# A change to a kernel

A Trainium2 kernel in raw Bass. Each change is traced through the code before it is run; then its result is given, and at the end why.

## The inputs

From the reference program:

~~~python
kernel_name = 'mk_perceiver_d2_seqx_r8_3d9806'
~~~

The reference program's inputs, by name, type and shape:

~~~text
x: float32 [32, 32, 128]
ctx_1024: float32 [32, 257, 128]
L0_attn_Wk: float32 [128, 128]
L0_attn_Wv: float32 [128, 128]
L0_attn_Wr: float32 [128, 128]
L0_attn_Wo: float32 [128, 128]
L0_attn_time_decay: float32 [128]
L0_attn_time_first: float32 [128]
L0_attn_time_mix_key: float32 [128]
L0_attn_time_mix_value: float32 [128]
L0_attn_time_mix_receptance: float32 [128]
L0_ffn_shared_up: float32 [512, 128]
L0_ffn_shared_gate: float32 [512, 128]
L0_ffn_shared_down: float32 [128, 512]
L0_ffn_routed_up: float32 [7, 512, 128]
L0_ffn_routed_gate: float32 [7, 512, 128]
L0_ffn_routed_down: float32 [7, 128, 512]
L0_ffn_router_w: float32 [7, 128]
L1_xattn_w1: float32 [128, 512]
L1_xattn_b1: float32 [512]
L1_xattn_w2: float32 [512, 128]
L1_xattn_b2: float32 [128]
L1_xattn_g1: float32 [128]
L1_xattn_beta1: float32 [128]
L1_xattn_g2: float32 [128]
L1_xattn_beta2: float32 [128]
L1_xattn_g3: float32 [128]
L1_xattn_beta3: float32 [128]
L1_attn_Wq: float32 [128, 128]
L1_attn_bq: float32 [128]
L1_attn_Wk: float32 [128, 128]
L1_attn_bk: float32 [128]
L1_attn_Wv: float32 [128, 128]
L1_attn_bv: float32 [128]
L1_attn_Wo: float32 [128, 128]
L1_attn_bo: float32 [128]
L1_attn_Whel: float32 [16, 64, 8]
L1_attn_bhel: float32 [16, 64]
L1_ffn_gate: float32 [128, 16]
L1_ffn_W1: float32 [16, 128, 256]
L1_ffn_b1: float32 [16, 256]
L1_ffn_W2: float32 [16, 256, 128]
L1_ffn_b2: float32 [16, 128]
~~~

## The kernel

This version passes the check below. Parts that the changes do not touch are left out, as marked.

~~~python
import math
from contextlib import ExitStack
import concourse.bass as bass
from concourse import mybir
F32 = mybir.dt.float32
F32R = mybir.dt.float32r
BF16 = mybir.dt.bfloat16
I32 = mybir.dt.int32
ALU = mybir.AluOpType
ACT = mybir.ActivationFunctionType
AX = mybir.AxisListType
P = 128
NSEQ, T, D = 32, 32, 128
NT = NSEQ * T // P
HT = NT // 2
HN = HT * P
SPT = P // T
SPH = SPT * HT
S = 257
EPS = 1e-5
NE0, FF0, TOP0 = 8, 512, 2
# ... lines 22 to 46 left out
def build(nc, d):
    with ExitStack() as ctx:
# ... lines 49 to 54 left out
        bank = [turn[k][:, :] for k in range(2)] + [pair[k][:, j, :] for k in range(3) for j in range(2)]
# ... lines 56 to 62 left out
        zerob = sb("zerob", [P, P], BF16)
        cq, ck = sb("cq", [P, 1]), sb("ck", [P, 1])
        X = sb("X", [P, NT, D])
# ... lines 66 to 85 left out
        yTh, yTl = sb("yTh", [P, NT * P], F32R), sb("yTl", [P, NT * P], F32R)
# ... lines 87 to 89 left out
        g3b = sb("g3b", [P, NT * P], BF16)
        wraw = sb("wraw", [P, W0C])
        wh = [sb(f"wh{k}", [P, W0C], F32R) for k in range(2)]
        wl = [sb(f"wl{k}", [P, W0C], F32R) for k in range(2)]
        xch = [sb(f"xch{k}", [P, HN], F32R) for k in range(2)]
        xcl = [sb(f"xcl{k}", [P, HN], F32R) for k in range(2)]
        ph = [sb(f"ph{k}", [P, HN], F32R) for k in range(2)]
        pl = [sb(f"pl{k}", [P, HN], F32R) for k in range(2)]
# ... lines 98 to 101 left out
        def mcol(name, k=0, n=None):
            a, w = MAT_AT[name]
            return mat[:, a + k:a + k + (w if n is None else n)]
# ... lines 105 to 108 left out
        def half(buf, h):
            return buf[:, h * HT:(h + 1) * HT, :].rearrange("p t h -> p (t h)")
        def yt(h):
            return YT[:, h * HN:(h + 1) * HN]
        def blk(ap, i):
            return ap[:, i * P:(i + 1) * P]
# ... lines 115 to 124 left out
        rw = lambda h: rexp(h, 0)
# ... lines 126 to 132 left out
        aslot = lambda k: arena[:, k * HN:(k + 1) * HN]
        rot = lambda n: aslot(n % 8)
        dot_q, dot_k = (lambda u: aslot(8 + u % 2)), (lambda u, k: aslot(10 + 2 * k + u % 2))
        rslot = lambda k: arena_r[:, k * HN:(k + 1) * HN]
# ... lines 137 to 142 left out
        vb_at = [Y2b[:, 0:HN], wraw[:, 0:HN], arena[:, 30 * HN:31 * HN], arena[:, 31 * HN:32 * HN],
                 Y2b[:, HN:2 * HN], wraw[:, HN:2 * HN], wraw[:, 2 * HN:3 * HN], slot(17)]
        vb = lambda t: vb_at[t]
        bias_at, ones = [ph[0], ph[1], pl[0]], pl[1]
        def hel_bias(k):
            r, c = (0, k) if k < 12 else (32, k - 12)
            return blk(bias_at[c // 4], c % 4), ones[:, 8 * r:8 * r + 256]
        def own_banks(rows):
            return pair[2][rows, :, :].rearrange("p j (i k t) -> p j i k t", i=2, k=2)[:, :, :, :, rows]
        def own_scores(u, p, rows):
            return sx(u)[rows, :].rearrange("p (i j k t) -> p j i k t", i=4, j=2, k=2)[:, :, 2 * p:2 * p + 2]
# ... lines 154 to 166 left out
        y_hi, y_lo = sem("y_hi"), sem("y_lo")
        c_scores, c_max, c_probs, c_key, c_ptr, c_pT, c_out, c_x = (
            sem("c_" + n) for n in ("scores", "max", "probs", "key", "ptr", "pT", "out", "x"))
        k_turned, k_seq, k_spread, k_key = (sem("k_" + n) for n in ("turned", "seq", "spread", "key"))
        r_decay = sem("r_decay")
        r_omt, r_w, r_kvr, r_er, r_arg, r_relu, r_exp, r_rw, r_out = (
# ... lines 173 to 179 stand in the diff
        h_e, h_eh, h_ec, h_hel, h_sq, h_n2, h_inv, h_norm, h_d, h_dq, h_dk, h_v, h_vb = (
            sem("h_" + n) for n in ("e", "eh", "ec", "hel", "sq", "n2", "inv", "norm", "d", "dq", "dk", "v", "vb"))
        h_s, h_sxa, h_sxd, h_sub, h_exp, h_sum, h_et, h_ets, h_pv, h_o, h_out, h_x = (
            sem("h_" + n) for n in ("s", "sxa", "sxd", "sub", "exp", "sum", "et", "ets", "pv", "o", "out", "x"))
        moe = [{n: sem(f"moe{k}_{n}") for n in (
            "wload", "whi", "wsplit", "gbc", "xcm", "xch", "xcp", "gate", "mm", "act", "mul", "hi", "prod", "down",
            "copied", "back", "x")} for k in range(2)]
        stored = sem("stored")
# ... lines 188 to 194 stand in the diff
        FREE0 = {"mul": 2, "prod": 4, "down": 2, "xcm": 2, "mm": 2 * NF0, "act": 1}
        FREE1 = {"mul": 2 * NF1, "prod": 4, "down": 4, "act": 4}
        SUMMED = [[len(s) * (n - 1) + at + 1 + free["down"] for at in last]
                  for s, n, last, free in ((STEPS0, NE0 // 2, LAST0, FREE0), (STEPS1, NE1 // 4, LAST1, FREE1))]
        WC = FF0
# ... lines 200 to 207 stand in the diff
            eng.nop(nofuse=True)
        block = ctx.enter_context(nc.Block())
        @block.sync
        def _(sp):
            xv = d["x"].rearrange("(t p) h -> p t h", p=P)
            sp.dma_start(X[:, :, :], xv).then_inc(x_loaded, 16)
            sp.dma_start(con[:, :], d["con"]).then_inc(con_loaded, 16)
            sp.dma_start(zlast[:, :], d["zlast"].rearrange("s t h -> s (t h)")).then_inc(zl_loaded, 16)
            for t in range(NT):
                sp.dma_start(zT[:, SPT * t:SPT * t + SPT, :], d["zT"][t]).then_inc(zT_loaded[t], 16)
                sp.dma_start(z[:, SPT * t:SPT * t + SPT, :, :], d["z"][t]).then_inc(z_loaded[t], 16)
# ... lines 219 to 224 stand in the diff
            for k, (w, cols, n) in enumerate(((d["w0"], W0C, NE0), (d["w1"], W1C, NE1 // 2))):
                m = moe[k]
                if k == 1:
# ... lines 228 to 234 stand in the diff
                        .then_inc(m["wload"], 16)
            ov = d["out"].rearrange("(t p) h -> p t h", p=P)
            for h in range(2):
                sp.wait_ge(moe[1]["x"], h + 1)
                sp.dma_start(ov[:, h * HT:(h + 1) * HT, :], X[:, h * HT:(h + 1) * HT, :]).then_inc(stored, 16)
            sp.wait_ge(stored, 32)
        @block.tensor
        def _(pe):
            turns = [0]
            def turn4(src):
# ... lines 245 to 249 left out
                for i in range(HT):
                    last = pe.transpose(blk(bank[n % 2], i), src(i), ident)
                last.then_inc(tr_done, 1)
                return n + 1
            def mm3(out, ah, al, bh, bl, start, stop):
                pe.matmul(out, ah, bh, start=start, stop=False)
                pe.matmul(out, ah, bl, start=False, stop=False)
                return pe.matmul(out, al, bh, start=False, stop=stop)
            def cross(call, between=None):
                def scores(t):
                    u = NT * call + t
# ... lines 261 to 268 left out
                def turn_probs(t):
                    u = NT * call + t
# ... lines 271 to 274 left out
                    for c in range(2):
                        last = pe.transpose(blk(b, c), blk(cprobs(t), c), ident)
                    last.then_inc(c_ptr, 1)
                def weigh(t):
                    u = NT * call + t
# ... lines 280 to 291 left out
                for t in range(NT + 1):
                    if t < NT:
                        turn_probs(t)
                    if between is not None:
# ... lines 296 to 300 left out
            def logits(name, ne, call, tiles):
                for t in tiles:
                    last = pe.matmul(LOGITS[call][:, t * NE1:t * NE1 + ne], blk(YT, t), mcol(name), start=True, stop=True)
                last.then_inc(m_logits, 1)
            def turn_gates(rows, call):
# ... lines 306 to 312 stand in the diff
                pe.wait_ge(m["copied"], h + 1)
                for i in range(HT):
                    last = pe.transpose(blk(BACK[h], i), blk(moe_copy(h), i), ident)
                last.then_inc(m["back"], 1)
# ... lines 317 to 369 stand in the diff
                def spread(i, q):
                    k, h, f = STEPS1[q % len(STEPS1)]
                    expert = 4 * i + q // (2 * NF1)
                    pe.wait_ge(m["mul"], len(STEPS1) * i + q - 2 * NF1 + NF1 + FREE1["mul"])
                    own_wait(pe)
                    pe.matmul(bank[h], selb[:, bass.ds(expert + (NE0 + 1), 1)].to_broadcast([P, P]),
                              g3b[:, h * HN:(h + 1) * HN], start=True, stop=True).then_inc(m["gbc"], 1)
                def up(i, q):
                    k, h, f = STEPS1[q % len(STEPS1)]
                    base = len(STEPS1) * i
                    cols = slice(h * HN, (h + 1) * HN)
                    if h == 0 and f == 0 and k % 2 == 0:
                        pe.wait_ge(m["wsplit"], WCH1 * (2 * i + q // (4 * NF1) + 1))
                    pe.wait_ge(m["act"], base + q - 3 + FREE1["act"])
                    a = slice((k % 2) * 2 * FF1 + f * P, (k % 2) * 2 * FF1 + (f + 1) * P)
                    mm3(UP1[q % 4], wh[k // 2][:, a], wl[k // 2][:, a], yTh[:, cols], yTl[:, cols], True, True)\
                        .then_inc(m["mm"], 1)
                def down(i, q, whole):
                    k, h, f = STEPS1[q]
                    pe.wait_ge(m["prod"], len(STEPS1) * i + q + 1 + FREE1["prod"])
                    c = slice((k % 2) * 2 * FF1 + FF1 + f * P, (k % 2) * 2 * FF1 + FF1 + (f + 1) * P)
                    mm3(acc[h], wh[k // 2][:, c], wl[k // 2][:, c], ph4[q % 4], pl4[q % 4], False, whole)\
                        .then_inc(m["down"], 1)
                pe.wait_ge(y_lo, 6)
                for q in range(3):
                    up(0, q)
                pe.wait_ge(m_shift, 2)
                for h in range(2):
                    pe.matmul(acc[h], zerob[:, :], g3b[:, h * HN:(h + 1) * HN], start=True, stop=False)
                turn_gates(3 * NE1, 1)
                for h in range(2):
                    pe.wait_ge(m_g3, 3 + h)
                    spread(0, 2 * h)
                for h in range(2):
                    pe.wait_ge(m_gf, h + 1)
                    pe.matmul(acc[h], mb2[:, :], g3f[:, h * HN:(h + 1) * HN], start=False, stop=False)
                def body(i, last):
                    for q in range(len(STEPS1)):
                        if not last or q + 3 < len(STEPS1):
                            if (q + 3) % NF1 == 0:
                                spread(i, q + 3)
                            up(i, q + 3)
                        down(i, q, last and q in LAST1)
                bodies(pe, NE1 // 4, body)
                for h in range(2):
                    turn_back(m, h)
            def spread_keys():
# ... lines 417 to 419 left out
                for h in range(2):
                    pe.matmul(bank[4 + h], seqT[:, :], zlast[:, h * HN:(h + 1) * HN], start=True, stop=True)\
# ... lines 422 to 442 left out
            mixed(1, 0)
            mixed(0, 2)
            pe.wait_ge(c_x, NT)
# ... lines 446 to 461 stand in the diff
                for i in range(HT):
                    y = blk(yt(h), i)
                    last = pe.matmul(blk(bank[2 + h], i), y, y, start=True, stop=True)
                last.then_inc(a_scores, 1)
            for h in range(2):
                n = turn4(lambda i: blk(sprob(h), i))
                pe.wait_ge(feat_ready, n)
                for i in range(HT):
                    last = pe.matmul(blk(bank[6 + h], i), blk(spT(h), i), Y[:, h * HT + i, :], start=True, stop=True)
# ... lines 471 to 480 left out
            for h in range(2):
# ... lines 482 to 484 left out
                for f in range(FFD // P):
# ... lines 486 to 490 left out
                    pe.matmul(bank[2 + u % 2], blk(mcol("dw1"), f), yt(h), start=True, stop=True).then_inc(f_h, 1)
                pe.wait_ge(f_relu, (h + 1) * (FFD // P))
                pe.wait_ge(c_pT, 2 * NT)
                for i in range(HT):
                    for f in range(FFD // P):
                        last = pe.matmul(blk(bank[4 + h], i), blk(hid(h), f * HT + i), blk(mcol("dw2"), f),
# ... lines 497 to 505 left out
            def dots(u, w):
                h, g = HEL[u]
                cols = slice(h * HN, (h + 1) * HN)
# ... lines 509 to 524 left out
                mm3(bank[w], blk(xch[w], g), blk(xcl[w], g), yTh[:, cols], yTl[:, cols], True, True).then_inc(h_d, 1)
            def rotate(u, w, j):
# ... lines 527 to 532 left out
                cols = slice((pr // 4) * 256, (pr // 4 + 1) * 256)
# ... lines 534 to 540 left out
            def score(u, p):
# ... lines 542 to 550 left out
                for i in range(2):
                    cols = slice((2 * p + i) * P, (2 * p + i + 1) * P)
                    for k in range(2):
                        for n, (a, b) in enumerate(((rot(4 * u + k), rot(4 * u + 2 + k)), (dot_q(u), dot_k(u, k)))):
                            for j in range(2):
                                rows = slice(64 * j, 64 * j + 64)
# ... lines 557 to 608 left out
            for u in range(len(HEL) + 2):
                if u % 4 == 0 and u < len(HEL):
                    pe.wait_ge(y_lo, 3 + u // 4)
# ... lines 612 to 631 left out
                if 2 <= u <= 5:
# ... lines 633 to 638 left out
                    else:
                        for t in (2 * (u - 4), 2 * (u - 4) + 1):
                            values(HT + t, blk(bank[0], t))
# ... lines 642 to 651 left out
            for h in range(2):
# ... lines 653 to 656 left out
                logits("gate", NE1, 1, range(h * HT, (h + 1) * HT))
            moe1()
        @block.scalar
        def _(act):
            count = {"turn": 0, "step": 0, "norm": 0}
            def step(ins):
                count["step"] += 1
                ins.then_inc(act_step, 1)
                act.wait_ge(act_step, count["step"])
            def copy_turned(dst):
# ... lines 667 to 669 left out
                act.activation(dst, bank[n % 2], ACT.Copy).then_inc(feat_ready, 1)
            def inverse_std(*halves):
                hs = slice(halves[0] * HT, (halves[-1] + 1) * HT)
                count["norm"] += 1
                act.wait_ge(n_var, count["norm"])
                step(act.activation(ry[:, hs], mv[:, hs, 1], ACT.Ln, bias=eps[:, :]))
                act.activation(ry[:, hs], ry[:, hs], ACT.Exp, scale=-0.5).then_inc(n_inv, 1)
            def round_turned(h):
# ... lines 678 to 683 stand in the diff
            act.wait_ge(eps_ready, 1)
            act.wait_ge(k_turned, 1)
            act.activation(seqT[:, :], bank[6][0:SPT, 0:P], ACT.Copy).then_inc(k_seq, 1)
            inverse_std(0, 1)
            act.preload_act_table(ACT.Gelu_apprx_tanh)
            for h in range(2):
                act.wait_ge(k_spread, h + 1)
                act.activation(half(zkey, h), bank[4 + h], ACT.Copy).then_inc(k_key, 1)
# ... lines 692 to 701 left out
            for g, (w, mix) in enumerate((("Wk", "tmk"), ("Wv", "tmv"), ("Wr", "tmr"))):
                act.activation(mix_w(0, g), mcol(w), ACT.Copy, scale=vcol(mix)).then_inc(r_w, 1)
                act.activation(mix_w(1, g), mcol(w), ACT.Copy, scale=omt[:, g:g + 1]).then_inc(r_w, 1)
# ... lines 705 to 710 stand in the diff
                act.wait_ge(r_relu, 2 * h + 1)
                act.activation(rexp(h, 0), rexp(h, 0), ACT.Relu, bias=step_bias[:, 0:1]).then_inc(r_relu, 1)
                act.activation(rexp(h, 1), rexp(h, 1), ACT.Exp, scale=-1.0).then_inc(r_exp, 1)
# ... lines 714 to 720 left out
                inverse_std(h)
                copy_turned(yt(h))
                round_turned(h)
# ... lines 724 to 748 stand in the diff
                    if 0 <= c < WCH0 and not (last and k == 1):
                        weights_hi(m, 2 * i + k + 1, (k + 1) % 2, c, 2 * NF0 * (2 * i + k) + FREE0["down"])
                    act.wait_ge(m["mul"], base + q + 1 + FREE0["mul"])
                    act.wait_ge(m["down"], base + q + FREE0["down"] - 1)
                    if last and q == len(STEPS0) - 1:
                        act.preload_act_table_set(LN_EXP)
                    act.activation(ph[q % 2][:, :], UP0[q % 4], ACT.Copy).then_inc(m["hi"], 1)
                    if last and q == len(STEPS0) - NF0:
                        copy_sum(m, 0)
# ... lines 758 to 768 stand in the diff
                copy_turned(yt(h))
            for h in range(2):
                act.wait_ge(a_masked, h + 1)
                for i in range(HT):
                    t = h * HT + i
                    last = act.activation(blk(sprob(h), i), blk(smask(h), i), ACT.Exp, bias=nmx[:, t:t + 1],
# ... lines 775 to 789 left out
            for h in range(2):
                copy_turned(yt(h))
                act.wait_ge(c_key, 2 * NT)
                for f in range(FFD // P):
                    u = h * (FFD // P) + f
                    act.wait_ge(f_h, u + 1)
                    act.activation(hid(h)[:, f * HN:(f + 1) * HN], bank[2 + u % 2], ACT.Relu,
# ... lines 797 to 799 left out
            def squares(m):
                if m >= 2:
                    act.wait_ge(h_n2, m - 1)
                for j in range(2):
                    n = 2 * m + j
                    act.wait_ge(h_hel, n + 1)
                    act.activation(sq(m)[:, j * HN:(j + 1) * HN], bank[2 + n % 4], ACT.Square).then_inc(h_sq, 1)
# ... lines 807 to 810 left out
            def extract(u, p):
# ... lines 812 to 814 left out
                for j in (2, 3):
                    rows = slice(T * j, T * j + T)
# ... lines 817 to 830 left out
            for u in range(len(HEL) + 2):
# ... lines 832 to 850 left out
                if u >= 2:
# ... lines 852 to 854 left out
                    act.activation(ets(u - 2), bank[0], ACT.Copy).then_inc(h_ets, 1)
# ... lines 856 to 874 left out
            act.sem_inc(m["act"], FREE1["act"])
# ... lines 876 to 880 left out
            def relu(i, q):
                base = len(STEPS1) * i
                m = moe[1]
                act.wait_ge(m["mm"], base + q + 1)
                act.wait_ge(m["mul"], base + q - 1 + FREE1["mul"])
# ... lines 886 to 890 left out
            def body1(i, last):
                m, base = moe[1], len(STEPS1) * i
                for q in range(len(STEPS1)):
                    act.wait_ge(m["mul"], base + q + 1 + FREE1["mul"])
                    act.wait_ge(m["down"], base + q - 3 + FREE1["down"])
                    act.activation(ph4[q % 4], UP1[q % 4], ACT.Copy).then_inc(m["hi"], 1)
# ... lines 897 to 900 left out
            for h in range(2):
                act.wait_ge(m_g3, 3 + h)
                c = slice(h * HN, (h + 1) * HN)
                act.activation(g3f[:, c], g3b[0:3 * NE1, c], ACT.Copy).then_inc(m_gf, 1)
            bodies(act, NE1 // 4, body1)
# ... lines 906 to 908 left out
        def _(pool):
            pool.memset(zerob[:, :], 0.0)
# ... lines 911 to 916 left out
            pool.memset(g3b[:, :], 0.0)
# ... lines 918 to 925 left out
            pool.sem_inc(const_ready, 1)
            def y_rest(h, n):
                pool.wait_ge(y_hi, n)
                c = slice(h * HN, (h + 1) * HN)
                pool.tensor_tensor(yTl[:, c], YT[:, c], yTh[:, c].bitcast(F32), ALU.subtract).then_inc(y_lo, 1)
            def weights_lo(m, nch, load, k):
                for c in range(nch):
                    cols = slice(c * WC, (c + 1) * WC)
                    pool.wait_ge(m["whi"], nch * load + c + 1)
                    pool.tensor_tensor(wl[k][:, cols], wraw[:, cols], wh[k][:, cols].bitcast(F32), ALU.subtract)\
                        .then_inc(m["wsplit"], 1)
            def pool_body0(i, last):
# ... lines 938 to 946 stand in the diff
            for b in bias_at:
                pool.memset(b[:, :].bitcast(F32), 0.0)
            pool.memset(ones[:, :].bitcast(F32), 0.0).then_inc(pool_step, 1)
# ... lines 950 to 953 left out
            parts = [(wh[0][:, :], wl[0][:, :], mcol("Whel", 0, W0C)),
                     (wh[1][:, 0:HN], wl[1][:, 0:HN], mcol("Whel", W0C, HN)),
                     (xch[0][:, :], xcl[0][:, :], mcol("WqD")), (xch[1][:, :], xcl[1][:, :], mcol("WkD"))]
# ... lines 957 to 962 left out
            def add_squares(m):
# ... lines 964 to 967 left out
                pool.tensor_tensor(n2(m).rearrange("p (j m) -> p j m", j=2), s4[:, :, 0], s4[:, :, 1], ALU.add)\
# ... lines 969 to 974 left out
            def split_pair(load, k, free):
                m = moe[1]
                pool.wait_ge(m["wload"], 16 * load + 16)
                if free is not None:
                    pool.wait_ge(m["down"], free)
                for c in range(WCH1):
                    cols = slice(c * WC, (c + 1) * WC)
                    own_wait(pool)
                    pool.tensor_copy(wh[k][:, cols], wraw[:, cols]).then_inc(m["whi"], 1)
                for c in range(WCH1):
                    cols = slice(c * WC, (c + 1) * WC)
                    pool.wait_ge(m["whi"], WCH1 * load + c + 1)
                    pool.tensor_tensor(wl[k][:, cols], wraw[:, cols], wh[k][:, cols].bitcast(F32), ALU.subtract)\
                        .then_inc(m["wsplit"], 1)
# ... lines 989 to 997 left out
        def _(dve):
            count = {"step": 0, "norm": 0}
            def step(ins):
                count["step"] += 1
                ins.then_inc(dve_step, 1)
                dve.wait_ge(dve_step, count["step"])
# ... lines 1004 to 1039 left out
            def cross(call, between=None):
                def top(t):
                    dve.wait_ge(c_scores, NT * call + t + 1)
# ... lines 1043 to 1045 left out
                def last_key(t):
# ... lines 1047 to 1051 left out
                    dve.scalar_tensor_tensor(v, zkey[:, t, :], weight, v, ALU.mult, ALU.add).then_inc(c_key, 1)
                def result(t):
                    dve.wait_ge(c_key, NT * call + t + 1)
                    dve.wait_ge(c_out, NT * call + t + 1)
                    o = bank[6 + t % 2]
                    if call == 0:
                        dve.tensor_tensor(X[:, t, :], o[:, 0:D], X[:, t, :], ALU.add).then_inc(c_x, 1)
                    else:
                        dve.scalar_tensor_tensor(Y2[:, t, :], o[:, 0:D], ssum[:, t:t + 1], Y2[:, t, :],
                                                 ALU.mult, ALU.add).then_inc(c_x, 1)
                if call == 1:
                    top(0)
                    top(1)
                for t in range(NT + 2):
                    if t < NT:
                        u = NT * call + t
# ... lines 1068 to 1074 left out
                    if between is not None:
                        between(t)
                    if call == 1 and t + 2 < NT:
                        top(t + 2)
                dve.wait_ge(c_x, (call + 1) * NT)
            def over_experts(v, ne):
                return v[:, :].rearrange("p (t a) -> p t a", a=1).to_broadcast([P, NT, ne])
            def softmax_router(ne, r0, call):
                dve.wait_ge(m_logits, 2 * call + 2)
                lg = LOGITS[call][:, 0:NT * NE1].rearrange("p (t e) -> p t e", e=NE1)[:, :, 0:ne]
                step(dve.tensor_reduce(gs1[:, :], lg, AX.X, ALU.max))
                dve.tensor_tensor(gq[:, :, 0:ne], lg, over_experts(gs1, ne), ALU.subtract).then_inc(m_shift, 1)
                dve.wait_ge(m_exp, call + 1)
                step(dve.tensor_reduce(gs1[:, :], gq[:, :, 0:ne], AX.X, ALU.add))
                step(dve.reciprocal(gs1[:, :], gs1[:, :]))
                step(dve.tensor_tensor(gp[:, :, r0:r0 + ne], gq[:, :, 0:ne], over_experts(gs1, ne), ALU.mult))
            def keep_top(k, ne, r0, rev):
# ... lines 1092 to 1094 left out
                for j in range(k):
                    step(dve.tensor_reduce(gs1[:, :], qv, AX.X, ALU.max))
                    step(dve.tensor_tensor(rv, qv, over_experts(gs1, ne), ALU.is_equal))
                    step(dve.tensor_tensor(rv, rv, order, ALU.mult))
                    step(dve.tensor_reduce(gs1[:, :], rv, AX.X, ALU.max))
                    step(dve.tensor_tensor(rv, rv, over_experts(gs1, ne), ALU.is_equal))
# ... lines 1101 to 1107 stand in the diff
                step(dve.tensor_tensor(r, g, p3[0], ALU.subtract))
# ... lines 1109 to 1117 stand in the diff
                dve.wait_ge(m["back"], h + 1)
                dve.tensor_tensor(half(X, h), BACK[h], half(X, h), ALU.add).then_inc(m["x"], 1)
            dve.wait_ge(x_loaded, 16)
            layernorm((0, 1), X, Y)
            dve.wait_ge(k_key, 2)
            var = [0, 0]
            def first_half(t):
                if t == 5:
                    dve.wait_ge(c_x, HT)
                    var[0] = statistics((0,), X)
                if t == NT:
                    normal((0,), X, Y, var[0])
            cross(0, first_half)
            var[1] = statistics((1,), X)
# ... lines 1132 to 1136 left out
            step(dve.tensor_tensor(step_bias[:, 0:1], tdn[:, :], vcol("tf"), ALU.add))
            dve.tensor_scalar(step_bias[:, 1:2], step_bias[:, 0:1], -1.0, None, ALU.mult)
            step(dve.tensor_scalar(tdt.rearrange("p (b t) -> p b t", t=T), newseq, tdn[:, :], None, ALU.add))
            normal((1,), X, Y, var[1])
            mx, num, den = (r[:, 1:HN + 1] for r in run)
            mxp, nump, denp = (r[:, 0:HN] for r in run)
            for h in range(2):
                K, past, kept = bank[2 + 3 * h], rexp(h, 0), rexp(h, 2)
                dve.wait_ge(r_kvr, 2 * h + 1)
                step(dve.tensor_tensor_scan(mx, tdt, K, NEG, ALU.add, ALU.max))
                step(dve.scalar_tensor_tensor(past, mxp, vcol("tf"), K, ALU.subtract, ALU.subtract))
                step(dve.tensor_scalar(kept, past, -FAR, None, ALU.max))
                dve.memset(first(past), NEG).then_inc(r_arg, 1)
# ... lines 1150 to 1156 stand in the diff
                V, kv, top = bank[3 + 3 * h], rmix(h, 0), rmix(h, 1)
                dve.wait_ge(r_kvr, 3 * h + 2)
                dve.wait_ge(r_exp, 3 * h + 2)
                step(dve.tensor_tensor(kv, E2S, V, ALU.mult))
                dve.tensor_tensor_scan(num, E1S, kv, 0.0, ALU.mult, ALU.add)
                dve.tensor_tensor_scan(den, E1S, E2S, 0.0, ALU.mult, ALU.add)
# ... lines 1163 to 1166 left out
                dve.tensor_tensor(later(top), later(nump), later(top), ALU.add)
                step(dve.tensor_tensor(later(E), later(denp), later(E), ALU.add))
                if h == 1:
                    normal((0,), X, Y, var[0])
                dve.wait_ge(r_er, h + 1)
                step(dve.scalar_tensor_tensor(mo, rmix(h, 2), 1.0, E, ALU.add, ALU.mult))
                step(dve.reciprocal(mo, mo))
                dve.tensor_tensor(rw(h), top, mo, ALU.mult).then_inc(r_rw, 1)
# ... lines 1175 to 1191 stand in the diff
            def input_lo(un, g):
# ... lines 1193 to 1200 stand in the diff
                dve.wait_ge(m["act"], base + q + 1 + FREE0["act"])
                dve.wait_ge(m["mm"], base + q + 1 + FREE0["mm"])
# ... lines 1203 to 1215 stand in the diff
                        gated(i, q + 1)
                    dve.wait_ge(m["hi"], len(STEPS0) * i + q + 1)
                    dve.tensor_tensor(pl[q % 2][:, :], UP0[q % 4], ph[q % 2][:, :].bitcast(F32), ALU.subtract)\
# ... lines 1219 to 1227 stand in the diff
                dve.wait_ge(m["x"], h + 1)
                normal((h,), X, Y, statistics((h,), X))
            for h in range(2):
                hs = slice(h * HT, (h + 1) * HT)
# ... lines 1232 to 1234 left out
                step(dve.tensor_tensor(s3, bank[2 + h].rearrange("p (t k) -> p t k", t=HT), causal, ALU.add))
                step(dve.tensor_reduce(nmx[:, hs], s3, AX.X, ALU.max))
                dve.tensor_scalar(nmx[:, hs], nmx[:, hs], -float(D) ** -0.5, None, ALU.mult).then_inc(a_masked, 1)
            for h in range(2):
                hs = slice(h * HT, (h + 1) * HT)
                dve.wait_ge(tok_ready, 9 + h)
                step(dve.reciprocal(ssum[:, hs], ssum[:, hs]))
            def attended(h):
                dve.wait_ge(a_out, h + 1)
                for i in range(HT):
                    t = h * HT + i
                    last = dve.scalar_tensor_tensor(Y2[:, t, :], blk(bank[6 + h], i), ssum[:, t:t + 1], Y[:, t, :],
                                                    ALU.mult, ALU.add)
# ... lines 1248 to 1264 left out
            def stage_bias():
                dve.wait_ge(bias_loaded, 16)
                dve.wait_ge(bias_zero, 2)
                for c, b in enumerate(bias_at):
                    raw = wraw[0:34, c * HN:(c + 1) * HN]
# ... lines 1270 to 1273 left out
            def decoder_sum(h):
# ... lines 1275 to 1281 left out
                dve.tensor_tensor(half(Y2, h), bank[4 + h], half(Y2, h), ALU.add).then_inc(f_sum, 1)
# ... lines 1283 to 1300 left out
            def mask_dot(u):
# ... lines 1302 to 1306 left out
                dve.tensor_scalar(dot_k(u, 1), bank[1], bias, ccol("maskB"), ALU.add, ALU.mult).then_inc(h_dk, 1)
            def extract(u, p):
# ... lines 1309 to 1311 left out
                for j in (0, 1):
                    rows = slice(T * j, T * j + T)
                    last = dve.tensor_copy(own_scores(u, p, rows), own_banks(rows))
                last.then_inc(h_sxd, 1)
            def normalise(m):
# ... lines 1317 to 1319 left out
                for j in range(2):
                    n = 2 * m + j
                    inv = n2(m)[:, j * 256:(j + 1) * 256].rearrange("p (b s) -> p b s", s=T // 2)
                    for c in range(2):
                        out = rot(n).rearrange("p (b c s) -> p c b s", c=2, s=T // 2)[:, c]
                        src = bank[2 + n % 4][:, c * 256:(c + 1) * 256].rearrange("p (b s) -> p b s", s=T // 2)
# ... lines 1326 to 1347 left out
            def result(u):
# ... lines 1349 to 1351 left out
                for j in range(SPT):
                    rows = slice(T * j, T * j + T)
                    inv = hsum(u)[rows, :].rearrange("p (i s a) -> p i s a", i=4, a=1).to_broadcast([T, HT, 4, HD])
                    src = bank[1][rows, :].rearrange("p (i b s x) -> p b i s x", i=4, b=4, s=4)[:, j]
# ... lines 1356 to 1358 left out
                if g == 3:
                    dve.wait_ge(h_o, u + 1)
                    v = Y[:, h * HT:(h + 1) * HT, :]
                    dve.tensor_tensor(v, v, along("bv"), ALU.add).then_inc(tok_ready, 1)
                    xv = X[:, h * HT:(h + 1) * HT, :]
                    step(dve.tensor_tensor(xv, xv, along("bo"), ALU.add))
            def add_out(h):
                dve.wait_ge(h_out, h + 1)
                dve.tensor_tensor(half(X, h), bank[1], half(X, h), ALU.add).then_inc(h_x, 1)
# ... lines 1368 to 1407 left out
            dve.sem_inc(m["mul"], FREE1["mul"])
            dve.sem_inc(m["prod"], FREE1["prod"])
# ... lines 1410 to 1417 left out
            def weigh(i, q):
# ... lines 1419 to 1423 left out
                dve.tensor_tensor(UP1[q % 4], act_out[q % 2], bank[h], ALU.mult).then_inc(m["mul"], 1)
            def body1(i, last):
                for q in range(len(STEPS1)):
# ... lines 1427 to 1429 left out
                    dve.tensor_tensor(pl4[q % 4], UP1[q % 4], ph4[q % 4].bitcast(F32), ALU.subtract)\
                        .then_inc(m["prod"], 1)
# ... lines 1432 to 1435 left out
def kernel(**inputs):
# ... lines 1437 to 1482 left out
    rows = {"g1": a["L1_xattn_g1"], "be1": a["L1_xattn_beta1"], "g2": a["L1_xattn_g2"], "be2": a["L1_xattn_beta2"],
# ... lines 1484 to 1506 left out
    gate = np.concatenate([a["L0_ffn_shared_gate"][None], a["L0_ffn_routed_gate"]])
    up = np.concatenate([a["L0_ffn_shared_up"][None], a["L0_ffn_routed_up"]])
    down = np.concatenate([a["L0_ffn_shared_down"][None], a["L0_ffn_routed_down"]])
    down = down.transpose(0, 2, 1).reshape(NE0, FF0 // P, P, D).transpose(0, 2, 1, 3).reshape(NE0, P, FF0)
# ... lines 1511 to 1529 left out
~~~

## The check

Each version is built for the chip and then run in the instruction-level simulator with its race detector on. The run must end, and the outputs must be finite and agree with the reference within bounds. A version can fail by a data race, a semaphore race, a deadlock, NaN or inf, wrong values, a read of memory that it has not written, or a refusal by the build. The simulator fills memory that was never written with NaN and refuses most reads of bytes that still belong to an earlier tile.

## Change 1, to the kernel above

~~~diff
--- before.py
+++ after.py
@@ -173,7 +173,8 @@
             sem("r_" + n) for n in ("omt", "w", "kvr", "er", "arg", "relu", "exp", "rw", "out"))
         m_logits, m_shift, m_exp, m_parts, m_gT, m_g3, m_gf = (
             sem("m_" + n) for n in ("logits", "shift", "exp", "parts", "gT", "g3", "gf"))
-        LOGITS, GATES_T = [bank[4], bank[6]], [bank[3:5], bank[0:2]]
+        LOGITS, MIXED_OUT = [bank[0], bank[6]], [bank[2], bank[6]]
+        GATES_T = [[b.bitcast(BF16) for b in two] for two in (bank[6:8], bank[0:2])]
         a_scores, a_masked, a_out, a_y2 = (sem("a_" + n) for n in ("scores", "masked", "out", "y2"))
         f_h, f_relu, f_out, f_sum = (sem("f_" + n) for n in ("h", "relu", "out", "sum"))
         h_w, bias_loaded, h_bias, bias_zero = sem("h_w"), sem("bias_loaded"), sem("h_bias"), sem("bias_zero")
@@ -188,7 +189,7 @@
         NF0, NF1 = FF0 // P, FF1 // P
         STEPS0 = [(k, h, f) for k in range(2) for h in range(2) for f in range(NF0)]
         STEPS1 = [(k, h, f) for k in range(4) for h in range(2) for f in range(NF1)]
-        GBC0, GATE0, UP0 = bank[0], bank[2], [bank[1], bank[3], bank[4], bank[5]]
+        GBC0, GATE0, UP0 = bank[0], bank[2], [bank[3], bank[4], bank[5], bank[1]]
         UP1 = bank[2:6]
         BACK = [bank[0], bank[3]]
         LAST0, LAST1 = ((len(s) - n - 1, len(s) - 1) for s, n in ((STEPS0, NF0), (STEPS1, NF1)))
@@ -200,8 +201,10 @@
         WCH0, WCH1 = W0C // WC, W1C // WC
         ph4 = [b[:, 0:HN] for b in ph] + [b[:, W1C:W1C + HN] for b in wh]
         pl4 = [b[:, 0:HN] for b in pl] + [b[:, W1C:W1C + HN] for b in wl]
-        def bodies(eng, n, body):
-            with eng.Fori(0, n - 1) as i:
+        def bodies(eng, n, body, peeled=0):
+            for i in range(peeled):
+                body(i, False)
+            with eng.Fori(peeled, n - 1) as i:
                 body(i, False)
             body(n - 1, True)
         def own_wait(eng):
@@ -219,6 +222,7 @@
             sp.dma_start(vec[:, :], d["vec"]).then_inc(rw_loaded, 16)
             n = MAT_AT["dw1"][0]
             sp.dma_start(mat[:, 0:n], d["mat"][:, 0:n]).then_inc(rw_loaded, 16)
+            sp.dma_start(wraw[:, :], d["w0"][0]).then_inc(moe[0]["wload"], 16)
             sp.dma_start(mat[:, n:MAT_W], d["mat"][:, n:MAT_W]).then_inc(par_loaded, 16)
             sp.dma_start(row[:, :], d["row"].to_broadcast([P, ROW_W])).then_inc(par_loaded, 16)
             sp.dma_start(mb2[:, :], d["mb2"]).then_inc(par_loaded, 16)
@@ -228,7 +232,7 @@
                     sp.wait_ge(moe[0]["wsplit"], NE0 * WCH0)
                     sp.dma_start(wraw[0:34, :], d["hbias"]).then_inc(bias_loaded, 16)
                     sp.wait_ge(h_pv, len(HEL))
-                sp.dma_start(wraw[:, 0:cols], w[0]).then_inc(m["wload"], 16)
+                    sp.dma_start(wraw[:, 0:cols], w[0]).then_inc(m["wload"], 16)
                 with sp.Fori(1, n) as e:
                     sp.wait_ge(m["wsplit"], (WCH0, WCH1)[k] * e)
                     sp.dma_start(wraw[:, 0:cols], w[bass.ds(e, 1), :, :].rearrange("e p n -> p (e n)"))\
@@ -306,7 +310,7 @@
                 pe.wait_ge(m_parts, call + 1)
                 for h in range(2):
                     for i in range(HT):
-                        last = pe.transpose(blk(GATES_T[call][h].bitcast(BF16), i)[0:rows, :],
+                        last = pe.transpose(blk(GATES_T[call][h], i)[0:rows, :],
                                             parts_of(rows // 3)[:, h * HT + i, :], identb[:, :])
                     last.then_inc(m_gT, 1)
             def turn_back(m, h):
@@ -317,53 +321,75 @@
             acc = [bank[6], bank[7]]
             def moe0():
                 m = moe[0]
-                def spread(expert, un, g=None):
+                def spread(expert, un, g):
                     h = un % 2
                     if g is not None:
                         pe.wait_ge(m["xcp"], g)
                     own_wait(pe)
                     pe.matmul(GBC0, selb[:, bass.ds(expert, 1)].to_broadcast([P, P]),
                               g3b[:, h * HN:(h + 1) * HN], start=True, stop=True).then_inc(m["gbc"], 1)
+                def gate(i, q):
+                    k, h, f = STEPS0[q % len(STEPS0)]
+                    pe.wait_ge(m["act"], len(STEPS0) * i + q + FREE0["act"])
+                    a, cols = slice(f * P, (f + 1) * P), slice(h * HN, (h + 1) * HN)
+                    mm3(GATE0, wh[k][:, a], wl[k][:, a], yTh[:, cols], yTl[:, cols], True, True)\
+                        .then_inc(m["gate"], 1)
+                def value(q, xh, xl):
+                    k, h, f = STEPS0[q % len(STEPS0)]
+                    b = slice(FF0 + f * P, FF0 + (f + 1) * P)
+                    mm3(UP0[q % 4], wh[k][:, b], wl[k][:, b], xh, xl, True, True).then_inc(m["mm"], 1)
+                def shared_value(q):
+                    cols = slice(STEPS0[q][1] * HN, (STEPS0[q][1] + 1) * HN)
+                    value(q, yTh[:, cols], yTl[:, cols])
                 def up(i, q, last=False):
                     k, h, f = STEPS0[q % len(STEPS0)]
-                    expert = 2 * i + q // (2 * NF0)
+                    shared = isinstance(i, int) and i == 0 and q < 2 * NF0
+                    expert, un = 2 * i + q // (2 * NF0), q // NF0
                     if h == 0 and f == 0:
                         pe.wait_ge(m["wsplit"], WCH0 * (expert + 1))
-                    if f == 1 and not (last and q > len(STEPS0) - NF0):
-                        spread(2 * i + (q // NF0 + 1) // 2, q // NF0 + 1, 4 * i + q // NF0 + 1)
-                    pe.wait_ge(m["act"], len(STEPS0) * i + q + FREE0["act"])
-                    a, b = slice(f * P, (f + 1) * P), slice(FF0 + f * P, FF0 + (f + 1) * P)
-                    cols = slice(h * HN, (h + 1) * HN)
-                    mm3(GATE0, wh[k][:, a], wl[k][:, a], yTh[:, cols], yTl[:, cols], True, True)\
-                        .then_inc(m["gate"], 1)
+                    if f == 1 and not (last and q > len(STEPS0) - NF0) and not (shared and h == 0):
+                        spread(2 * i + (un + 1) // 2, un + 1, None if shared else 4 * i + un - 1)
+                    gate(i, q)
+                    if shared:
+                        shared_value(q)
+                        return
                     if f == 0:
-                        pe.wait_ge(m["xcp"], 4 * i + q // NF0 + 1)
-                    mm3(UP0[q % 4], wh[k][:, b], wl[k][:, b], xch[h][:, :], xcl[h][:, :], True, True)\
-                        .then_inc(m["mm"], 1)
+                        pe.wait_ge(m["xcp"], 4 * i + un - 1)
+                    value(q, xch[h][:, :], xcl[h][:, :])
                 def down(i, q, whole):
                     k, h, f = STEPS0[q]
+                    opens = isinstance(i, int) and i == 0 and q in (0, NF0)
                     pe.wait_ge(m["prod"], len(STEPS0) * i + q + 1 + FREE0["prod"])
                     c = slice(2 * FF0 + f * P, 2 * FF0 + (f + 1) * P)
-                    mm3(acc[h], wh[k][:, c], wl[k][:, c], ph[q % 2][:, :], pl[q % 2][:, :], False, whole)\
+                    mm3(acc[h], wh[k][:, c], wl[k][:, c], ph[q % 2][:, :], pl[q % 2][:, :], opens, whole)\
                         .then_inc(m["down"], 1)
-                pe.wait_ge(m_g3, 2)
-                pe.wait_ge(y_lo, 2)
-                for h in range(2):
-                    pe.matmul(acc[h], zerob[:, :], g3b[:, h * HN:(h + 1) * HN], start=True, stop=False)
-                spread(0, 0)
-                pe.sem_inc(m["mm"], FREE0["mm"])
-                pe.sem_inc(m["down"], FREE0["down"])
-                up(0, 0)
-                up(0, 1)
                 def body(i, last):
                     for q in range(len(STEPS0)):
-                        if not last or q + 2 < len(STEPS0):
+                        ready = 4 if isinstance(i, int) and i == 0 else 0
+                        if ready and q == 0:
+                            gate(i, 3)
+                        elif q + 2 >= ready and (not last or q + 2 < len(STEPS0)):
                             up(i, q + 2, last)
                         down(i, q, last and q in LAST0)
                         if last and q == len(STEPS0) - 3:
                             turn_back(m, 0)
-                bodies(pe, NE0 // 2, body)
-                turn_back(m, 1)
+                def first_values():
+                    pe.sem_inc(m["mm"], FREE0["mm"])
+                    pe.sem_inc(m["down"], FREE0["down"])
+                    pe.wait_ge(m["wsplit"], WCH0)
+                    pe.wait_ge(y_lo, 1)
+                    for q in range(3):
+                        shared_value(q)
+                def first_gates():
+                    shared_value(3)
+                    for q in range(3):
+                        gate(0, q)
+                def main():
+                    pe.wait_ge(m_g3, 2)
+                    pe.wait_ge(y_lo, 2)
+                    bodies(pe, NE0 // 2, body, 1)
+                    turn_back(m, 1)
+                return first_values, first_gates, main
             def moe1():
                 m = moe[1]
                 pe.sem_inc(m["down"], FREE1["down"])
@@ -446,16 +472,20 @@
             mixed(1, 1)
             mixed(1, 2)
             pe.wait_ge(const_ready, 1)
+            first_values, first_gates, main = moe0()
             for h in range(2):
                 pe.wait_ge(r_rw, h + 1)
                 for i in range(HT):
-                    last = pe.matmul(blk(bank[2 + h], i), blk(rw(h), i), mcol("Wo"), start=True, stop=True)
+                    last = pe.matmul(blk(MIXED_OUT[h], i), blk(rw(h), i), mcol("Wo"), start=True, stop=True)
                 last.then_inc(r_out, 1)
+                if h == 1:
+                    first_values()
                 n = turn4(lambda i: Y[:, h * HT + i, :])
                 pe.wait_ge(feat_ready, n)
                 logits("router", NE0 - 1, 0, range(h * HT, (h + 1) * HT))
+            first_gates()
             turn_gates(3 * NE0, 0)
-            moe0()
+            main()
             for h in range(2):
                 n = turn4(lambda i: Y[:, h * HT + i, :])
                 pe.wait_ge(feat_ready, n)
@@ -678,6 +708,12 @@
                 act.wait_ge(feat_ready, count["turn"])
                 c = slice(h * HN, (h + 1) * HN)
                 act.activation(yTh[:, c], YT[:, c], ACT.Copy).then_inc(y_hi, 1)
+            def weights_hi(m, load, k, c, free):
+                act.wait_ge(m["wload"], 16 * load + 16)
+                if free is not None:
+                    act.wait_ge(m["down"], free)
+                cols = slice(c * WC, (c + 1) * WC)
+                act.activation(wh[k][:, cols], wraw[:, cols], ACT.Copy).then_inc(m["whi"], 1)
             scale = float(D) ** -0.5
             LN_EXP = "natural_log_exp_and_others"
             act.preload_act_table_set(LN_EXP)
@@ -705,6 +741,8 @@
             copy_turned(yt(0))
             inverse_std(1)
             copy_turned(yt(1))
+            for c in range(WCH0):
+                weights_hi(moe[0], 0, 0, c, None)
             for h in range(2):
                 act.wait_ge(r_arg, 2 * h + 1)
                 act.activation(rexp(h, 1), rexp(h, 0), ACT.Relu, scale=-1.0, bias=step_bias[:, 1:2]).then_inc(r_relu, 1)
@@ -724,25 +762,27 @@
             act.wait_ge(const_ready, 1)
             act.wait_ge(m_shift, 1)
             act.activation(gq[:, :, 0:NE0 - 1], gq[:, :, 0:NE0 - 1], ACT.Exp).then_inc(m_exp, 1)
-            def weights_hi(m, load, k, c, free):
-                act.wait_ge(m["wload"], 16 * load + 16)
-                if free is not None:
-                    act.wait_ge(m["down"], free)
-                cols = slice(c * WC, (c + 1) * WC)
-                act.activation(wh[k][:, cols], wraw[:, cols], ACT.Copy).then_inc(m["whi"], 1)
             def copy_sum(m, h):
                 act.wait_ge(m["down"], SUMMED[m is moe[1]][h])
                 act.activation(moe_copy(h), bank[6 + h], ACT.Copy).then_inc(m["copied"], 1)
             def body0(i, last):
                 m, base = moe[0], len(STEPS0) * i
-                for q in range(len(STEPS0)):
-                    k, h, f = STEPS0[q]
+                peeled = isinstance(i, int) and i == 0
+                def silu(q):
                     act.wait_ge(m["gate"], base + q + 1)
                     act.wait_ge(m["mul"], base + q + FREE0["mul"] - 1)
                     act.activation(act_out[q % 2], GATE0, ACT.Silu).then_inc(m["act"], 1)
+                if peeled:
+                    silu(0)
+                for q in range(len(STEPS0)):
+                    k, h, f = STEPS0[q]
+                    if not peeled:
+                        silu(q)
+                    elif q + 1 < len(STEPS0):
+                        silu(q + 1)
                     un = q // NF0
-                    if f == 1 and not (last and un == 3):
-                        act.wait_ge(m["xcm"], 4 * i + un + 2 + FREE0["xcm"])
+                    if f == 1 and not (last and un == 3) and not (peeled and un == 0):
+                        act.wait_ge(m["xcm"], 4 * i + un + FREE0["xcm"])
                         act.wait_ge(m["mm"], NF0 * (4 * i + un) + FREE0["mm"])
                         act.activation(xch[(un + 1) % 2][:, :], GBC0, ACT.Copy).then_inc(m["xch"], 1)
                     c = q % (2 * NF0) - 2
@@ -758,11 +798,7 @@
             m = moe[0]
             act.sem_inc(m["act"], FREE0["act"])
             act.preload_act_table(ACT.Silu)
-            for c in range(WCH0):
-                weights_hi(m, 0, 0, c, None)
-            act.wait_ge(m["xcm"], 1 + FREE0["xcm"])
-            act.activation(xch[0][:, :], GBC0, ACT.Copy).then_inc(m["xch"], 1)
-            bodies(act, NE0 // 2, body0)
+            bodies(act, NE0 // 2, body0, 1)
             copy_sum(m, 1)
             for h in range(2):
                 inverse_std(h)
@@ -938,9 +974,9 @@
                 weights_lo(moe[0], WCH0, 2 * i + 1, 1)
                 if not last:
                     weights_lo(moe[0], WCH0, 2 * i + 2, 0)
+            weights_lo(moe[0], WCH0, 0, 0)
             for h in range(2):
                 y_rest(h, h + 1)
-            weights_lo(moe[0], WCH0, 0, 0)
             bodies(pool, NE0 // 2, pool_body0)
             pool.wait_ge(moe[0]["down"], SUMMED[0][1])
             pool.wait_ge(tok_ready, 8)
@@ -1101,7 +1137,7 @@
                     step(dve.scalar_tensor_tensor(qv, rv, -2.0, qv, ALU.mult, ALU.add))
                 step(dve.scalar_tensor_tensor(pv, qv, 0.0, pv, ALU.is_lt, ALU.mult))
                 step(dve.tensor_reduce(gs1[:, :], pv, AX.X, ALU.add))
-            def routing_parts(w, call):
+            def routing_parts(w, call, meanwhile=None):
                 p3 = [parts_of(w)[:, :, a * w:(a + 1) * w] for a in range(3)]
                 r, g = gr[:, :, 0:w], gp[:, :, 0:w]
                 step(dve.tensor_copy(p3[0], g))
@@ -1109,9 +1145,11 @@
                 step(dve.tensor_copy(p3[1], r))
                 step(dve.tensor_tensor(r, r, p3[1], ALU.subtract))
                 dve.tensor_copy(p3[2], r).then_inc(m_parts, 1)
+                if meanwhile is not None:
+                    meanwhile()
                 for h in range(2):
                     dve.wait_ge(m_gT, 2 * call + h + 1)
-                    src = GATES_T[call][h].bitcast(BF16)[0:3 * w, 0:HN]
+                    src = GATES_T[call][h][0:3 * w, 0:HN]
                     c = slice(h * HN, (h + 1) * HN)
                     dve.tensor_copy(g3b[0:3 * w, c], src).then_inc(m_g3, 1)
             def add_experts(m, h):
@@ -1150,7 +1188,7 @@
                 dve.memset(first(kept), 0.0).then_inc(r_arg, 1)
             def out_projected(h):
                 dve.wait_ge(r_out, h + 1)
-                step(dve.tensor_tensor(half(X, h), bank[2 + h], half(X, h), ALU.add))
+                step(dve.tensor_tensor(half(X, h), MIXED_OUT[h], half(X, h), ALU.add))
                 var[h] = statistics((h,), X)
             for h in range(2):
                 E2S, E1S, E = (rexp(h, k) for k in range(3))
@@ -1175,17 +1213,16 @@
             out_projected(1)
             normal((1,), X, Y, var[1])
             dve.wait_ge(const_ready, 1)
+            m = moe[0]
+            dve.sem_inc(m["mul"], FREE0["mul"])
+            dve.sem_inc(m["prod"], FREE0["prod"])
+            dve.sem_inc(m["xcm"], FREE0["xcm"])
             softmax_router(NE0 - 1, 1, 0)
             keep_top(TOP0, NE0 - 1, 1, "rev0")
             step(dve.tensor_scalar(gs1[:, :], gs1[:, :], 1e-9, None, ALU.add))
             step(dve.reciprocal(gs1[:, :], gs1[:, :]))
             step(dve.tensor_tensor(gp[:, :, 1:NE0], gp[:, :, 1:NE0], over_experts(gs1, NE0 - 1), ALU.mult))
             step(dve.memset(gp[:, :, 0:1], 1.0))
-            routing_parts(NE0, 0)
-            m = moe[0]
-            dve.sem_inc(m["mul"], FREE0["mul"])
-            dve.sem_inc(m["prod"], FREE0["prod"])
-            dve.sem_inc(m["xcm"], FREE0["xcm"])
             def scale_input(un, g):
                 dve.wait_ge(m["gbc"], g + 1)
                 dve.tensor_tensor(GBC0, GBC0, yt(un % 2), ALU.mult).then_inc(m["xcm"], 1)
@@ -1193,8 +1230,6 @@
                 dve.wait_ge(m["xch"], g + 1)
                 dve.tensor_tensor(xcl[un % 2][:, :], GBC0, xch[un % 2][:, :].bitcast(F32), ALU.subtract)\
                     .then_inc(m["xcp"], 1)
-            scale_input(0, 0)
-            input_lo(0, 0)
             def gated(i, q):
                 base = len(STEPS0) * i
                 up = UP0[q % 4]
@@ -1203,13 +1238,15 @@
                 dve.tensor_tensor(up, act_out[q % 2], up, ALU.mult).then_inc(m["mul"], 1)
             def next_input(i, q, last):
                 f, un = q % NF0, q // NF0 + 1
-                if last and un >= 4 or f > 1:
+                peeled = isinstance(i, int) and i == 0
+                if last and un >= 4 or f > 1 or peeled and un < 2:
                     return
                 if f == 0:
-                    dve.wait_ge(m["xcp"], 4 * i + un)
-                    scale_input(un, 4 * i + un)
+                    if not (peeled and un == 2):
+                        dve.wait_ge(m["xcp"], 4 * i + un - 2)
+                    scale_input(un, 4 * i + un - 2)
                 else:
-                    input_lo(un, 4 * i + un)
+                    input_lo(un, 4 * i + un - 2)
             def body0(i, last):
                 for q in range(len(STEPS0)):
                     if not last or q + 1 < len(STEPS0):
@@ -1219,9 +1256,8 @@
                         .then_inc(m["prod"], 1)
                     if not last or q + 1 < len(STEPS0):
                         next_input(i, q + 1, last)
-            gated(0, 0)
-            next_input(0, 0, False)
-            bodies(dve, NE0 // 2, body0)
+            routing_parts(NE0, 0, lambda: gated(0, 0))
+            bodies(dve, NE0 // 2, body0, 1)
             var = [0, 0]
             for h in range(2):
                 add_experts(m, h)
~~~

### Trace

1. Hunks in order.
- LOGITS[0] moves from bank 4 to bank 0. MIXED_OUT = banks 2 and 6. GATES_T[0] moves to banks 6 and 7.
- UP0 is reordered to banks 3, 4, 5, 1.
- `bodies` gains `peeled`.
- SP: the first `w0` load is issued earlier, and the old first load now runs only for k == 1.
- `turn_gates` loses a bitcast, since GATES_T is already BF16.
- PE `moe0`: split into `first_values`, `first_gates` and `main`. Expert 0 reads yTh/yTl directly. The zero matmul is gone and `opens` carries the start. The gbc, xcp, xcm and xch counts drop by two units.
- ACT: `weights_hi` for load 0 runs before the r_arg waits, `silu` runs one step ahead in the peeled body, and the first xch copy is removed.
- Pool: `weights_lo` comes before `y_rest`.
- DVE: the three `sem_inc` move earlier, `gated(0, 0)` runs between m_parts and the m_gT waits, and body 0 is peeled.

2. `bodies(…, 1)`: body(0, False) is unrolled, then Fori(1, 3) gives 1 and 2, then body(3, True). The old form was 0..2 then 3, so the trips are 0, 1, 2, 3 either way. PE, ACT and DVE all peel. Pool does not, and its counts do not depend on peeling. moe1 passes peeled=0. Closed.

3. SP: does wload still count 16 per load? The early DMA gives 16; Fori e=1 waits wsplit >= 3 (WCH0 = 3) and gives 32. For k=1 the DMA now sits inside the `if`, after `wait_ge(h_pv, len(HEL))`. One load is in flight at a time, so no wait can be met by a mixture.

4. Early weights: ACT writes wh[0] on wload >= 16, and Pool writes wl[0] on whi 1..3. Neither of these waits is on PE. `first_values` waits wsplit >= 3 and y_lo >= 1. y_lo 1 needs y_hi 1, from `round_turned(0)`, which needs the h=0 turn that PE issued before `first_values`. No cycle. Both wh and wl are their own tensors; whether the omitted lines alias them during the mixing stage is not printed.

5. Banks at the mixing output. K, V of half 0 are banks 2, 3; of half 1, banks 5, 6 (`bank[2 + 3 * h]`, `bank[3 + 3 * h]`). MIXED_OUT[1] = bank 6 is written after r_rw >= 2, and rw(1) comes after `kv = E2S * V` on DVE. Values 0..2 go to banks 3, 4, 5, also after r_rw >= 2. The third projection's bank is unseen, but rw(h) depends on its result through r_er. Closed.

6. LOGITS[0] = bank 0 against `turn4`. The visible `copy_turned` calls come in pairs, so half 0 turns in bank 0 and half 1 in bank 1. Half 0's logits follow `wait_ge(feat_ready, n)`, so the turned data is already copied. Half 1 turns in bank 1 and leaves the logits intact. With an odd count before it, half 1 would overwrite them; the starting count lies partly in omitted lines. start=True clears only bits (the Trainium skill, PSUM), and no group is open there. `shared_value(3)` goes to bank 1 after half 1's feat_ready wait.

7. First gates. gate(0,0) needs act >= 1, which ACT adds after m_shift; m_shift needs both m_logits, issued earlier by PE. Bank 2 held MIXED_OUT[0], read by DVE before half 0 was normalised and turned. silu(0) needs gate >= 1 and mul >= 1; DVE's sem_inc of 2 precedes the router. gate(0,1) needs act 2. silu(1) needs mul >= 2, present, giving act 3 for gate(0,2). Then turn_gates waits m_parts, which DVE raises without waiting for PE. gated(0,0) needs act >= 2 and mm >= 9; both exist before turn_gates. No cycle.

8. GATES_T[0] in banks 6 and 7: bank 6's last reader is `out_projected(1)`, long before m_parts. DVE copies it to g3b and m_g3 reaches 2, which `main` awaits before any down writes acc. Apart from the gate copies, DVE and ACT meanwhile use banks 2 and 3, never 6 or 7. Closed by `pe.wait_ge(m_g3, 2)`.

9. Accumulators without the zero matmul: down(0,0) starts acc[0], and down(0,4) starts acc[1]. In mm3 only the first of three takes start. It covers all 512 columns and clears the whole bank's bits. In Fori `i` is not an int, and body 3 has i != 0, so neither reopens. The down counts remain 16 per body, so SUMMED holds.

10. Peeled body, first trips. PE q=0: gate(0,3) needs act 4 = silu(2), issued by ACT at q=1 after mul >= 3 and its hi. down 0 needs prod 5, from hi 1. q=1: only down 1. q=2: up(0,4): gate needs act 5 = silu(3); its value writes bank 3, whose q=0 readers finished under prod 5. DVE gated(0,3) needs act 5 and mm 12: 8 + 4 values. ACT at q=2 waits down >= 3 = down 0, before reusing ph[0]. Holds.

11. Middle trip. PE q=3: up(0,5) spreads expert 1 for unit 2, no xcp wait, into bank 0. The logits' readers finished before m_g3. DVE then does scale_input(2, 0): gbc >= 1, xcm 3. ACT at q=5 waits xcm >= 0+1+2 = 3 and writes xch[0]; DVE input_lo gives xcp 1. up(0,8) waits xcp >= 1 and wsplit >= 6. The load 1 chunks run at ACT q=2..4. DVE's wait for xch 1 precedes gated(0,6), but silu(6) needs only gate 7 and mul 7 = gated(0,4). No cycle. up(0,9) waits xcp >= 1 before spreading unit 3.

12. Body boundary: up(0,16) needs act 17 = silu(15), done at ACT q=14, and xcp >= 3 = unit 4. up(0,17) spreads expert 2, unit 5, after xcp 3. DVE scale_input(5, 3) gives xcm 6; ACT body 1 q=1 waits 4+0+2 = 6. DVE gated(0,16) needs silu(16), first in ACT body 1, whose mul >= 17 is met. ACT q=15's mul 18 = gated(0,15), already issued. Holds.

13. The xch reuse: ACT waits mm >= 4(4i+un)+8, meaning every value of unit un-1 is done, and that is the buffer's last reader. xcl follows through xch. The count includes the early shared values in the same order.

14. Last trip: with last, no spread for q > 12, no ACT copy for un == 3, and no DVE input for un >= 4. The spreads total 14, matching g up to 13. BACK[0] = bank 0 comes after xcp of the last unit; BACK[1] = bank 3 comes after the last down, with every prod done. Bank 1 as UP0[3] is freed by the last prod before the next `turn4`.

15. Values: gp column 0 is memset to 1.0, so the unscaled input of the shared expert gives the same result. yTh half 1 is read only after y_lo >= 2.

16. Weighing: every printed count and bank closes. The riskiest new accesses are the logits in bank 0, closed by the feat_ready wait if the turns are even, and the early write of wh[0], whose possible aliases are unseen. The forecast is a pass.

Verdict before the run: it passes the check (chance of passing: 80 in 100).

### Result

The version passed the check. It also gave the right result on a Trainium2 chip.

## Why change 1 passed

A near version failed with a data race:

~~~text
PsumBankConflict: PSUM bank conflict (core 0): DVE READ(turn0) and the earlier PE WRITE(turn0) both use PSUM bank 0, partitions 0-31, and nothing orders them: the earlier instruction is PE instruction #196 and engine DVE is only synchronized with PE instructions through #192.
Prior Instruction I-395 :  PE Matmult out=[dt.bfloat16@turn0_set+896:[[1024, 24], [1, 128]]] in=[dt.bfloat16@identb_set:[[128, 128], [1, 128]], dt.bfloat16@gpart_set+168:[[384, 128], [1, 24]]] start_tensor_calc=True stop_tensor_calc=True is_transpose=True tile_size=(128, 32) tile_position=(0, 0)  update:S[m_gT]++1
[cut]
~~~

From that version to this one:

~~~diff
--- before.py
+++ after.py
@@ -175,5 +175,5 @@
             sem("m_" + n) for n in ("logits", "shift", "exp", "parts", "gT", "g3", "gf"))
         LOGITS, MIXED_OUT = [bank[0], bank[6]], [bank[2], bank[6]]
-        GATES_T = [[bank[0].bitcast(BF16)[:, h * HN:(h + 1) * HN] for h in range(2)], [bank[h].bitcast(BF16) for h in range(2)]]
+        GATES_T = [[b.bitcast(BF16) for b in two] for two in (bank[6:8], bank[0:2])]
         a_scores, a_masked, a_out, a_y2 = (sem("a_" + n) for n in ("scores", "masked", "out", "y2"))
         f_h, f_relu, f_out, f_sum = (sem("f_" + n) for n in ("h", "relu", "out", "sum"))
@@ -367,6 +367,6 @@
                     for q in range(len(STEPS0)):
                         ready = 4 if isinstance(i, int) and i == 0 else 0
-                        if q + 3 == ready:
-                            gate(i, q + 3)
+                        if ready and q == 0:
+                            gate(i, 3)
                         elif q + 2 >= ready and (not last or q + 2 < len(STEPS0)):
                             up(i, q + 2, last)
~~~

The tightest place is the gate transpose in `turn_gates`. PE transposes four blocks for half 0, raises `m_gT`, and goes straight on to half 1. DVE waits only for `2 * call + h + 1`, so it may copy half 0 while PE writes half 1. That is safe only if the halves lie in different banks (or quadrants); `for two in (bank[6:8], bank[0:2])` provides different banks: bank 6 and bank 7.

The near version put both halves of `GATES_T[0]` into bank 0, as column ranges `h * HN:(h + 1) * HN`. Its message shows this. PE #196 writes at `turn0_set+896` (512 + 3 · 128, the last block of half 1) and raises `m_gT`, while DVE is synchronized only through #192, four transposes earlier. The columns are disjoint but the bank and partitions 0-31 are shared. The deciding rule is the PSUM page's: TensorE and VectorE must not use one bank × quadrant at once, whichever bytes each touches. The message reports the same conflict. The second hunk mends a separate fault that the message does not report: with `q + 3 == ready` the peeled body never issues gate(0,3). At q=1 it calls gate(0,4), which waits for act 5 = silu(3), and silu(3) waits for a fourth gate.

Banks 6 and 7 are also free then. `out_projected(1)` has read bank 6 before the router runs, and `pe.wait_ge(m_g3, 2)` in `main` holds back every `down` into `acc` until both gate copies are done.

The trace in hindsight. The forecast was right. Step 8 came nearest: it cleared bank 6 of its earlier reader and both banks of the later accumulators. It never asked whether DVE's copy of half 0 can overlap PE's transposes of half 1, the hazard the near run shows; one bank per half closes it. The recounted values hold: act 4 for gate(0,3), prod 5, mm 12, xcm 3 and 6, and 14 spreads with g up to 13. Step 4 left possible aliases of `wh[0]` open, and step 6 inferred the turn parity partly from left-out lines; the pass settles both for the simulator, and the correct chip run is consistent with it.

To carry over. When a change moves PSUM outputs that are produced and signalled in halves, check that the reader released by the first signal uses a different bank (or quadrant) from the one the producer is still writing; disjoint columns do not suffice.
